# A change to a kernel

A Trainium2 kernel in raw Bass. Each change is traced through the code before it is run; then its result is given, and at the end why.

## The inputs

The reference program's inputs, by name, type and shape:

~~~text
x: float32 [128, 128, 256]
ctx_1024: float32 [128, 128, 256]
mask_1x1xSxS2_ik1: int32 [1, 1, 128, 128]
L0_attn_Wq: float32 [256, 256]
L0_attn_bq: float32 [256]
L0_attn_Wk: float32 [256, 256]
L0_attn_bk: float32 [256]
L0_attn_Wv: float32 [256, 256]
L0_attn_bv: float32 [256]
L0_attn_Wo: float32 [256, 256]
L0_attn_bo: float32 [256]
L0_xattn_wq_w: float32 [256, 256]
L0_xattn_wq_b: float32 [256]
L0_xattn_wk_w: float32 [256, 256]
L0_xattn_wk_b: float32 [256]
L0_xattn_wv_w: float32 [256, 256]
L0_xattn_wv_b: float32 [256]
L0_xattn_wo_w: float32 [256, 256]
L0_xattn_wo_b: float32 [256]
L0_ffn_W_fc: float32 [1024, 256]
L0_ffn_ln_w: float32 [1024]
L0_ffn_ln_b: float32 [1024]
L0_ffn_W_proj: float32 [256, 1024]
~~~

## The kernel

This version passes the check below. Parts that the changes do not touch are left out, as marked.

~~~python
from contextlib import ExitStack
import concourse.bass as bass
from concourse import mybir
F32, F16, BF16, I32 = mybir.dt.float32, mybir.dt.float16, mybir.dt.bfloat16, mybir.dt.int32
ALU = mybir.AluOpType
ACT = mybir.ActivationFunctionType
AX = mybir.AxisListType
P = 128
B, S, D = 128, 128, 256
H = 16
HD = D // H
F = 1024
G = 4
NG = B // G
T = G * S
KT = D // P
# ... lines 17 to 23 stand in the diff
BLOCKS = S // VW
WS = 8.0
SHIFT = WS * WS
EXP_SCALE = 1.0 / (HD ** 0.5 * SHIFT)
LN_EPS = 1e-5
GAMMA_EPS = 1e-6
MASKED = 1e-9
NEG = -1e30
# ... lines 32 to 39 stand in the diff
                 xWq, xbq, xWk, xbk, xWv, xbv, xWo, xbo, Wfc, lnw, lnb, Wp):
        self.x, self.ctx, self.mask = x, ctx, mask
        self.weights = [sWq, sWk, sWv, sWo, xWq, xWk, xWv, xWo]
        self.qk_biases = [sbq, sbk, xbq, xbk]
        self.v_biases, self.o_biases = [sbv, xbv], [sbo, xbo]
        self.Wfc, self.lnw, self.lnb, self.Wp = Wfc, lnw, lnb, Wp
class Shared:
    def __init__(self, sb):
        self.WT = sb("WT", [P, 8, 2, KT, D], F16)
        self.wfcT = sb("wfcT", [P, KT, F], F16)
        self.wpT = sb("wpT", [P, FT, D], F16)
        self.bcol = sb("bcol", [P, 4, KT])
        self.boB = sb("boB", [P, 2, D])
        self.lnwc = sb("lnwc", [P, FT])
        self.s2B = sb("s2B", [P, D])
        self.c2B = sb("c2B", [P, D])
        self.ident = sb("ident", [P, P])
        self.ident16 = sb("ident16", [P, P], F16)
        self.pick = sb("pick", [P, 2, P], BF16)
        self.sel = sb("sel", [P, FT // 2, KT], F16)
# ... lines 60 to 67 left out
    sb = lambda name, shape, dt=F32: stack.enter_context(nc.sbuf_tensor(name, shape, dt))
    ps = lambda name, shape, dt=F32: stack.enter_context(nc.psum_tensor(name, shape, dt))
    sem = lambda name: program.enter_context(nc.semaphore(name))
    return sb, ps, sem
def wait(engine, sem, count):
    if not isinstance(count, int) or count > 0:
        engine.wait_ge(sem, count)
# ... lines 75 to 77 left out
        sb, _, _ = allocators(nc, stack, stack)
# ... lines 79 to 153 left out
def setup(nc, program, ins, sh):
    WT, wfcT, wpT, bcol, boB, c2B, s2B = sh.WT, sh.wfcT, sh.wpT, sh.bcol, sh.boB, sh.c2B, sh.s2B
    ident, ident16, pick, mhalf = sh.ident, sh.ident16, sh.pick, sh.mhalf
    maskB, maskBT, maskcT, cntL, mfloor = sh.maskB, sh.maskBT, sh.maskcT, sh.cntL, sh.mfloor
    with ExitStack() as stack:
        sb, ps, sem = allocators(nc, stack, program)
# ... lines 160 to 162 left out
        wpT32 = sb("wpT32", [P, FT, D])
        lnb_col = sb("lnb_col", [P, FT])
        bv_col = sb("bv_col", [P, 2 * KT])
        bvB = sb("bvB", [P, 2, 2 * KT, P], F16)
        lnB = sb("lnB", [P, FT, P])
        ones = sb("ones", [P, P])
        asum = sb("asum", [P, 2])
        thr = sb("thr", [P, 2])
        nthr = sb("nthr", [P, 2])
        cntW = sb("cntW", [P, 1])
        imask = sb("imask", [P, S], I32)
        maskc = sb("maskc", [P, S])
        maskc2 = sb("maskc2", [P, 2, 2, HALF])
        ident2 = sb("ident2", [P, 2, 2, HALF])
        wnat = sb("wnat", [P, 8, KT, D])
        bank = ps("setup_bank", [P, 8, 512])
        w_in = [sem("w_in%d" % n) for n in range(8)]
        f_in, bias_in, lnb_in, lnw_in, mask_in = sem("f_in"), sem("bias_in"), sem("lnb_in"), sem("lnw_in"), sem("mask_in")
        zeroed, consts = sem("zeroed"), sem("consts")
        w_T, w_hi, w_lo = sem("w_T"), sem("w_hi"), sem("w_lo")
        abs_done, total_done, gamma_done, thr_done = sem("abs_done"), sem("total_done"), sem("gamma_done"), sem("thr_done")
        neg_done, tern_done = sem("neg_done"), sem("tern_done")
        fc_T, fc_out, pj_T, pj_out = sem("fc_T"), sem("fc_out"), sem("pj_T"), sem("pj_out")
# ... lines 186 to 192 stand in the diff
        def load_weights(sp):
            for n, w in enumerate(ORDER):
                sp.dma_start(wnat[:, w], ins.weights[w].rearrange("(m p) i -> p m i", p=P)).then_inc(w_in[n], 16)
            sp.dma_start(fnat[:, 0], ins.Wfc.rearrange("(t p) d -> p t d", p=P)).then_inc(f_in, 16)
            sp.dma_start(fnat[:, 1], ins.Wp.rearrange("(t p) h -> p t h", p=P)).then_inc(f_in, 16)
            sp.dma_start(lnb_col[:, :], ins.lnb.rearrange("(t p) -> p t", p=P), allow_slow_non_contiguous=True).then_inc(lnb_in, 16)
        def load_small(act):
            act.dma_start(imask[:, :], ins.mask[0, 0]).then_inc(mask_in, 16)
            for n, b in enumerate(ins.qk_biases):
                act.dma_start(bcol[:, n], b.rearrange("(m p) -> p m", p=P), allow_slow_non_contiguous=True).then_inc(bias_in, 16)
            for n, b in enumerate(ins.v_biases):
                act.dma_start(bv_col[:, n * KT:(n + 1) * KT], b.rearrange("(m p) -> p m", p=P), allow_slow_non_contiguous=True).then_inc(bias_in, 16)
            for n in range(2):
                act.dma_start(boB[:, n], ins.o_biases[n].partition_broadcast(P)).then_inc(bias_in, 16)
            act.dma_start(sh.lnwc[:, :], ins.lnw.rearrange("(t p) -> p t", p=P), allow_slow_non_contiguous=True).then_inc(lnw_in, 16)
        def constants(pool):
            nc.gpsimd.memset(sh.sel[:, :, :], 0.0).then_inc(zeroed, 1)
            for t in (ident, ident16):
# ... lines 211 to 215 left out
            pool.wait_ge(zeroed, 7)
            for t in (ident, ident16):
                nc.gpsimd.affine_select(out=t[:, :], in_=t[:, :], compare_op=ALU.not_equal, fill=1.0,
                                        base=0, pattern=[[-1, P]], channel_multiplier=1).then_inc(consts, 1)
            for r in range(2):
# ... lines 221 to 238 stand in the diff
                    for kt in range(KT):
                        last = nc.tensor.matmul(bank[:, 0, n * D:(n + 1) * D], bvB[:, a, n * KT + kt], WT[:, wo, wp, kt],
                                                start=(m == 0 and kt == 0), stop=(m == 2 and kt == KT - 1))
            last.then_inc(bo_mm, 1)
        def weights_high(act):
            for n, w in enumerate(ORDER):
                act.wait_ge(w_T, n + 1)
                nc.scalar.activation(WT[:, w, HI], bank[:, TURN[n], :].rearrange("p (k o) -> p k o", k=KT),
                                     ACT.Copy, scale=WS).then_inc(w_hi, 1)
            act.wait_ge(scaled, 1)
        def mask_parts(dve):
            dve.wait_ge(mask_in, 16)
            nc.vector.tensor_copy(maskc[:, :], imask[:, :]).then_inc(m_done, 1)
            dve.wait_ge(m_done, 1)
            nc.vector.tensor_scalar(maskc[:, :], maskc[:, :], 0.0, None, ALU.is_equal).then_inc(mc_done, 1)
            dve.wait_ge(mc_done, 1)
            nc.vector.tensor_reduce(cntW[:, :], maskc[:, :], AX.X, ALU.add).then_inc(cnt_done, 1)
            dve.wait_ge(consts, 2)
            for n in range(2):
                half = slice(HALF * n, HALF * (n + 1))
                nc.vector.tensor_copy(maskc2[:, n], maskc[:, half].unsqueeze(1).broadcast_to([P, 2, HALF]))
                nc.vector.tensor_copy(ident2[:, n], ident[:, half].unsqueeze(1).broadcast_to([P, 2, HALF])).then_inc(dup_done, 1)
# ... lines 261 to 272 stand in the diff
                nc.vector.scalar_tensor_tensor(WT[:, w, LO].rearrange("p k o -> p (k o)"), bank[:, TURN[n], :], WS,
                                               WT[:, w, HI].rearrange("p k o -> p (k o)"),
                                               ALU.mult, ALU.subtract).then_inc(w_lo, 1)
            dve.wait_ge(bo_mm, 1)
            nc.vector.scalar_tensor_tensor(boB[:, :, :].rearrange("p n d -> p (n d)"), bank[:, 0, :], 1.0 / WS,
                                           boB[:, :, :].rearrange("p n d -> p (n d)"), ALU.mult, ALU.add).then_inc(bo_done, 1)
        def ternary(dve):
            for n in range(2):
                half = slice(HALF * n, HALF * (n + 1))
                for h in range(2):
                    nc.vector.tensor_copy(pick[half, h, HALF * h:HALF * (h + 1)], ident[half, half])
            dve.wait_ge(cnt_done, 1)
            nc.vector.tensor_scalar(mfloor[:, :], cntW[:, :], 0.0, NEG, ALU.is_le, ALU.mult).then_inc(cnt_done, 1)
            for jq in range(4):
                for block in range(BLOCKS):
                    nc.vector.tensor_scalar(cntL[VW * jq:VW * (jq + 1), block:block + 1], cntW[VW * block:VW * (block + 1), :], WS, None,
                                            ALU.mult).then_inc(cnt_done, 1)
            dve.wait_ge(cnt_done, 2)
            nc.vector.tensor_scalar(mfloor[:, :], mfloor[:, :], MASKED * HD ** 0.5 * SHIFT, None, ALU.add).then_inc(cnt_done, 1)
            dve.wait_ge(m_mm, 1)
            nc.vector.tensor_copy(maskcT[:, :], bank[:, 5, 0:S])
            for n, to in enumerate((maskB, maskBT)):
                for h in range(2):
                    at = (2 * n + h) * S
# ... lines 297 to 299 left out
            nc.vector.tensor_scalar(thr[:, :], bank[:, 0, 0:2], 1.0 / (F * D), GAMMA_EPS, ALU.mult, ALU.add).then_inc(gamma_done, 1)
# ... lines 301 to 305 left out
            for n in range(2):
                nc.vector.tensor_scalar(neg[:, n], fnat[:, n], nthr[:, n:n + 1], None, ALU.is_lt).then_inc(neg_done, 1)
                dve.wait_ge(neg_done, n + 1)
                nc.vector.scalar_tensor_tensor(fnat[:, n], fnat[:, n], thr[:, n:n + 1], neg[:, n],
                                               ALU.is_gt, ALU.subtract).then_inc(tern_done, 1)
        def ternary_out(dve):
            for kt in range(KT):
                dve.wait_ge(fc_T, kt + 1)
                nc.vector.tensor_copy(wfcT[:, kt].rearrange("p (a h) -> p a h", a=2), bank[:, 2 * kt:2 * kt + 2, :]).then_inc(fc_out, 1)
        def mask_products(pe):
            pe.wait_ge(w_lo, 8)
            pe.wait_ge(dup_done, 2)
            nc.tensor.transpose(bank[:, 5, 0:S], maskc[:, :], ident[:, :])
            for n, (rows, cols) in enumerate(((ident2, maskc), (maskc2, ident))):
                for h in range(2):
                    at = (2 * n + h) * S
# ... lines 322 to 324 left out
            pe.wait_ge(bo_done, 1)
            nc.tensor.matmul(bank[:, 0, 0:2], ones[:, :], asum[:, :], start=True, stop=True).then_inc(total_done, 1)
# ... lines 327 to 351 left out
        def projection_out(act):
            for to in (wpT32, wpT):
                for half in range(2):
                    act.wait_ge(pj_T, half + 1)
                    nc.scalar.activation(to[:, 4 * half:4 * half + 4, :].rearrange("p (a t) d -> p a (t d)", a=2),
                                         bank[:, PROJECTION[half]:PROJECTION[half] + 2, :], ACT.Copy).then_inc(pj_out, 1)
# ... lines 358 to 387 left out
        prep.consts, prep.w_lo, prep.bo_done = consts, w_lo, bo_done
        return prep
class Chain:
    def __init__(self, name, sb, sem, first_weight):
# ... lines 392 to 394 left out
        self.which = 1 if self.cross else 0
# ... lines 396 to 405 left out
        self.qk = sb(n + "_qk", [P, 4, KT, T], F16)
        self.stk = sb(n + "_stk", [P, 2, 2, FT // 2, KT, T], F16)
        self.vals = sb(n + "_vals", [P, G * H * VC + VW - VC])
        self.mx = sb(n + "_mx", [P, G * H])
        self.negm = sb(n + "_negm", [P, G * H], F16)
        self.negmT = sb(n + "_negmT", [H, T], F16)
# ... lines 412 to 426 left out
        self.stacked = sem(n + "_stacked")
# ... lines 428 to 432 left out
        self.m_in = sem(n + "_m_in")
# ... lines 434 to 447 left out
def attention(nc, program, ins, sh, x2_dram, prep):
# ... lines 449 to 451 left out
    with ExitStack() as stack:
        sb, ps, sem = allocators(nc, stack, program)
# ... lines 454 to 465 left out
        ue = sb("ue", [P, BLOCKS, G, QUADS, HD + 1])
# ... lines 467 to 478 left out
        class Slot:
            def __init__(self, a, b, ga, gb, ra, rb):
                self.a, self.b, self.ga, self.gb, self.ra, self.rb = a, b, present(ga), present(gb), ra % 2, rb % 2
                self.go, self.gt = present(ga - 1), present(ga + 1)
                self.gq, self.gl = present(gb + 1), present(gb + 2)
        def slots(program, first, last):
            for n in range(first, last):
                i = n // 2 - 2
                program(Slot(crs, slf, i - 2, i, i, i) if n % 2 else Slot(slf, crs, i, i - 3, i, i + 1))
# ... lines 488 to 496 stand in the diff
                sp.dma_start(to.rearrange("p a b k s -> p (a b k) s"), split[:, :, :, :].rearrange("p a b d -> p (a b d)"),
                             transpose=True).then_inc(done, 16)
            def turn_context():
                if a.cross and s.gt is not None:
                    sp.wait_ge(cs_lo, s.gt + 1)
                    wait(sp, crs.v_mm, 2 * s.gt - 2)
                    turn(xs, chl[:, 1 - s.ra], c_turned)
            def turn_input():
                if s.gt is not None:
                    sp.wait_ge(a.xs_lo, s.gt + 1)
                    if a.cross:
                        wait(sp, crs.qk_mm, 4 * s.gt - 2)
                    else:
                        wait(sp, slf.v_mm, 2 * s.gt - 2)
                    turn(xs, a.xhl[:, (1 - s.ra) % a.rings], a.x_turned)
            def stacks(*blocks):
                if s.gq is not None:
                    for block in blocks:
                        stack_rows(sp, b, s.gq, 1 - s.rb, block)
            def load():
# ... lines 517 to 521 left out
                elif s.gt is not None and present(s.gt + 1) is not None:
# ... lines 523 to 525 left out
            def store():
                if a.cross and s.go is not None:
                    x2_group = x2_groups[s.go]
                    sp.wait_ge(crs.y_ready, s.go + 1)
                    sp.dma_start(x2_group, xn[:, :, :]).then_inc(stored, 16)
# ... lines 531 to 539 stand in the diff
            turn_input()
            stacks(2)
            maxima()
            store()
            load()
        def pool_slot(pool, s, bias_done=None):
            a, b = s.a, s.b
            def low(out, src, hi, hi_ready, lo_ready, count):
                pool.wait_ge(hi_ready, count)
                nc.gpsimd.tensor_tensor(out, src, hi, ALU.subtract).then_inc(lo_ready, 1)
            def low_outputs(ch, g, kt):
                if g is not None:
                    low(ahl[:, LO, kt], attT[:, kt], ahl[:, HI, kt], ch.a_hi, ch.a_lo, 2 * g + kt + 1)
            def low_context():
                if a.cross and s.gt is not None:
                    low(xs[:, LO], cin[:, :, :], xs[:, HI], cs_hi, cs_lo, s.gt + 1)
            def low_norm():
                if s.gt is not None:
                    low(xs[:, LO], xn[:, :, :], xs[:, HI], a.xs_hi, a.xs_lo, s.gt + 1)
            def residual():
                if s.go is not None:
                    pool.wait_ge(a.op_out, s.go + 1)
                    if not a.cross:
                        wait(pool, crs.xb_ready, s.go)
                    nc.gpsimd.tensor_tensor(xn[:, :, :] if a.cross else crs.src[:, :, :], xn[:, :, :], a.xb[:, 1 - s.ra],
                                            ALU.add).then_inc(a.y_ready, 1)
            def biased():
                if s.gt is not None:
# ... lines 568 to 571 left out
                    nc.gpsimd.tensor_tensor(a.xb[:, 1 - s.ra], a.src[:, :, :], sh.boB[:, a.which:a.which + 1, :].broadcast_to([P, G, D]),
                                            ALU.add).then_inc(a.xb_ready, 1)
            def deviations():
                if s.gl is not None:
                    pool.wait_ge(b.var_ready, s.gl + 1)
                    wait(pool, b.xn_ready, s.gl)
# ... lines 578 to 585 left out
            low_outputs(b, s.gb, 0)
            deviations()
        def act_slot(s):
            act = nc.scalar
            a, b = s.a, s.b
            def tile(n):
                if s.gq is not None:
                    act.wait_ge(b.qk_mm, 4 * s.gq + n + 1)
                    if n == 0:
                        wait(act, b.stacked, 16 * STACK_DMAS * s.gq)
                    act.activation(b.qk[:, 1 + n // 2, n % 2], pbank[:, n % 2], ACT.Identity,
                                   bias=sh.bcol[:, 2 * b.which + n // 2, n % 2:n % 2 + 1]).then_inc(b.qk_hi, 1)
            def exps(p):
                if s.gb is not None:
                    if p == 0 and s.go is not None:
                        act.wait_ge(a.pv_done, 4 * s.go + 4)
                    if p > 2 and p % 2:
                        act.wait_ge(b.pv_done, 4 * s.gb + (p - 3) // 2 + 1)
                    act.wait_ge(b.st_mm, 8 * s.gb + p + 1)
                    act.activation(prob[:, p % 3], ebank[:, :, :], ACT.Exp, scale=EXP_SCALE).then_inc(b.exp_done, 1)
            def split_outputs(ch, g, kt):
                if g is not None:
                    act.wait_ge(ch.aT_ready, 2 * g + kt + 1)
                    act.activation(ahl[:, HI, kt], attT[:, kt], ACT.Copy).then_inc(ch.a_hi, 1)
            def normalise(*batches):
                if s.gt is not None:
                    if 0 in batches:
                        act.wait_ge(a.nmr_ready, s.gt + 1)
                        if a.cross:
                            wait(act, slf.y_ready, s.gt + 1)
                        else:
                            wait(act, stored, 16 * s.gt - 64)
# ... lines 618 to 621 left out
            def split_norm():
                if s.gt is not None:
# ... lines 624 to 626 left out
                    else:
                        wait(act, crs.x_turned, 16 * s.gt - 32)
                    act.activation(xs[:, HI], xn[:, :, :], ACT.Copy).then_inc(a.xs_hi, 1)
            def split_context():
                if a.cross and s.gt is not None:
                    act.wait_ge(c_loaded, 16 * s.gt + 16)
                    act.wait_ge(slf.x_turned, 16 * min(s.gt + 3, NG) if isinstance(s.gt, int) else 16 * s.gt + 48)
                    act.activation(xs[:, HI], cin[:, :, :], ACT.Copy).then_inc(cs_hi, 1)
            def products_out():
                if s.go is not None:
# ... lines 637 to 639 left out
                    elif a.cross:
                        wait(act, slf.y_ready, min(s.go + 3, NG))
                        wait(act, stored, 16 * s.go)
                    else:
                        wait(act, stored, 16 * s.go - 32)
                    act.activation(xn[:, :, :].rearrange("p b d -> p (b d)"), pbank[:, :, :].rearrange("p a d -> p (a d)"),
                                   ACT.Copy, scale=1.0 / WS).then_inc(a.op_out, 1)
            def values_out(n):
                if s.ga is not None:
                    act.wait_ge(a.v_mm, 2 * s.ga + n + 1)
                    act.activation(a.vals[:, 2 * n * H * VC:2 * (n + 1) * H * VC].rearrange("p (a c) -> p a c", c=VC)[:, :, 0:HD],
                                   pbank[:, n].rearrange("p (a d) -> p a d", d=HD), ACT.Copy).then_inc(a.v_ready, 1)
# ... lines 652 to 658 stand in the diff
                    act.wait_ge(earg_ready, s.ga + 1)
                    act.activation(ew[:, :, :, :].rearrange("p t b q -> p (t b q)"), ew[:, :, :, :].rearrange("p t b q -> p (t b q)"), ACT.Exp, scale=HD ** -0.5).then_inc(ew_ready, 1)
            split_context()
            tile(0)
            tile(1)
# ... lines 664 to 683 left out
        def dve_slot(s):
            dve = nc.vector
            a, b = s.a, s.b
            def maximum(m):
                if s.ga is not None:
                    dve.wait_ge(a.s_mm, 8 * s.ga + m + 1)
# ... lines 690 to 692 left out
            def tile(n):
                if s.gq is not None:
                    dve.wait_ge(b.qk_hi, 4 * s.gq + n + 1)
                    dve.scalar_tensor_tensor(b.qk[:, 3 * (n // 2), n % 2], pbank[:, n % 2],
                                             sh.bcol[:, 2 * b.which + n // 2, n % 2:n % 2 + 1],
                                             b.qk[:, 1 + n // 2, n % 2], ALU.add, ALU.subtract).then_inc(b.qk_lo, 1)
            def masked_values():
                if s.gb is not None and b.cross:
                    dve.wait_ge(ew_ready, s.gb + 1)
                    dve.tensor_tensor(ue[:, :, :, :, HD].rearrange("p t b q -> p t (b q)"), ew[:, :, :, :].rearrange("p t b q -> p t (b q)"),
                                      sh.cntL[:, :].unsqueeze(2).broadcast_to([P, BLOCKS, G * QUADS]), ALU.mult).then_inc(ecnt_ready, 1)
                    for n in range(2):
                        dve.wait_ge(u_mm, 2 * s.gb + n + 1)
# ... lines 706 to 709 left out
            def outputs(ch, g, qd):
                if g is None:
                    return
                if qd:
                    dve.wait_ge(ch.ao_ready, 4 * g + qd)
                elif s.go is not None:
                    dve.wait_ge(a.ao_ready, 4 * s.go + 4)
                dve.wait_ge(ch.pv_done, 4 * g + qd + 1)
                dve.transpose(obank[:, 1], obank[:, 0]).then_inc(ch.o_turned, 1)
                dve.wait_ge(ch.o_turned, 4 * g + qd + 1)
                o = obank[:, 1].rearrange("p (b t c) -> p b t c", b=G, t=BLOCKS)[:, :, :, 0:HD + 1]
                if ch.cross:
# ... lines 722 to 724 left out
                    dve.tensor_tensor(o, o, ue[:, :, :, qd, :].rearrange("p t b c -> p b t c"), ALU.add).then_inc(ch.den_ready, 1)
                    dve.wait_ge(ch.den_ready, 4 * g + qd + 1)
                num, den = o[:, :, :, 0:HD], o[:, :, :, HD]
                recs = rec[:, qd].rearrange("p (b t) -> p b t", b=G)
                dve.reciprocal(recs, den).then_inc(ch.rec_ready, 1)
                dve.wait_ge(ch.rec_ready, 4 * g + qd + 1)
                kt, side = divmod(qd, 2)
                to = att[:, kt].rearrange("p (b t c) -> p b t c", b=G, t=BLOCKS)[:, :, :, HD * side:HD * (side + 1)]
                dve.tensor_tensor(to, num, recs.unsqueeze(3).broadcast_to([P, G, BLOCKS, HD]), ALU.mult).then_inc(ch.ao_ready, 1)
            def turn_att(ch, g, kt):
                if g is not None:
                    dve.wait_ge(ch.ao_ready, 4 * g + 2 * kt + 2)
                    dve.transpose(attT[:, kt], att[:, kt]).then_inc(ch.aT_ready, 1)
            def negate():
                if s.ga is not None:
                    dve.wait_ge(a.max_done, 8 * s.ga + 8)
# ... lines 741 to 744 left out
            def masked_arguments():
                if s.ga is not None and a.cross:
                    dve.wait_ge(m_turned, s.ga + 1)
                    dve.tensor_scalar(ew[:, :, :, :].rearrange("p t b q -> p (t b q)"), sbank[:, 1, 0:BLOCKS * G * QUADS], 0.0, MASKED * HD ** 0.5, ALU.min, ALU.add).then_inc(earg_ready, 1)
            def moments():
                if s.gl is not None:
# ... lines 751 to 762 left out
                    wait(dve, b.nmr_ready, s.gl)
# ... lines 764 to 776 left out
            outputs(b, s.gb, 0)
            maximum(4)
            maximum(5)
            outputs(b, s.gb, 1)
            turn_att(b, s.gb, 0)
            maximum(6)
            outputs(b, s.gb, 2)
# ... lines 784 to 787 left out
        def pe_slot(s):
            pe = nc.tensor
            a, b = s.a, s.b
            def add_mask(bank, mask):
                for h in range(2):
                    for r in range(2):
                        rows = slice(HALF * r, HALF * (r + 1))
                        pe.matmul(bank[:, r].rearrange("p (b s) -> p b s", b=G), sh.pick[rows, h], mask[rows, h].unsqueeze(1).broadcast_to([HALF, G, S]), start=(h == 0), stop=False, skip_group_check=True)
            def scores(m):
                if s.ga is None:
                    return
                g, eight = divmod(m, 2)
                if m == 0:
                    pe.wait_ge(a.stacked, 16 * STACK_DMAS * (s.ga + 1))
                    if a.cross:
                        pe.wait_ge(slf.mT_out, min(s.ga + 3, NG) if isinstance(s.ga, int) else s.ga + 3)
                    else:
                        wait(pe, crs.mT_out, s.ga - 2)
                        wait(pe, earg_ready, s.ga - 2)
                else:
                    pe.wait_ge(a.max_done, 8 * s.ga + m)
                if a.cross:
# ... lines 810 to 816 stand in the diff
            def shifted(p):
# ... lines 818 to 824 stand in the diff
                    pe.wait_ge(ue_ready, 2 * s.gb + 2)
                if b.cross:
# ... lines 827 to 833 stand in the diff
            def weighted(qd):
                if s.gb is None:
                    return
                pe.wait_ge(b.exp_done, 8 * s.gb + 2 * qd + 2)
                if qd:
                    pe.wait_ge(b.o_turned, 4 * s.gb + qd)
                elif s.go is not None:
                    pe.wait_ge(a.o_turned, 4 * s.go + 4)
                else:
# ... lines 843 to 849 stand in the diff
            def tile(n):
                if s.gq is None:
                    return
                if n == 0:
                    pe.wait_ge(b.x_turned, 16 * (s.gq + 1))
                    if s.gq == 0 and not b.cross:
                        pe.wait_ge(prep.w_lo, 8)
                if n < 2:
                    if s.gb is not None:
                        pe.wait_ge(b.v_ready, 2 * s.gb + n + 1)
                    elif s.ga is not None:
                        pe.wait_ge(a.qk_lo, 4 * s.ga + 4)
                else:
                    pe.wait_ge(b.qk_lo, 4 * s.gq + n - 1)
                if n == 2 and b.cross:
                    pe.wait_ge(c_turned, 16 * (s.gq + 1))
                moving = chl[:, 1 - s.rb] if n > 1 and b.cross else b.xhl[:, (1 - s.rb) % b.rings]
                for k, (part, wp) in enumerate(SPLITS):
                    for kt in range(KT):
                        last = pe.matmul(pbank[:, n % 2].rearrange("p (b s) -> p b s", b=G), sh.WT[:, (b.wq, b.wk)[n // 2], wp, kt, n % 2 * P:(n % 2 + 1) * P],
                                         moving[:, part, :, kt, :], start=(k == 0 and kt == 0), stop=(k == 2 and kt == KT - 1))
# ... lines 871 to 877 left out
            def products(*batches):
                if s.go is None:
                    return
                for g in batches:
                    if g == 0:
                        pe.wait_ge(a.a_lo, 2 * s.go + 2)
                        if s.gq is not None:
                            pe.wait_ge(b.qk_lo, 4 * s.gq + 4)
# ... lines 886 to 888 left out
            def values(*batches):
                if s.ga is None:
                    return
                for g in batches:
                    if g == 0:
                        if s.go is not None:
                            pe.wait_ge(a.op_out, s.go + 1)
                        elif s.gq is not None:
                            pe.wait_ge(b.qk_lo, 4 * s.gq + 4)
                    tokens = chl[:, s.ra] if a.cross else a.xhl[:, s.ra]
                    last = token_product(a.wv, g, lambda part, g, kt: tokens[:, part, g, kt, :])
                    if g % 2:
                        last.then_inc(a.v_mm, 1)
            def turn_maxima():
                if s.ga is None:
                    return
                pe.wait_ge(a.negm_ready, s.ga + 1)
                for g in range(G):
                    last = pe.transpose(sbank[0:H, 0, g * S // 2:(g + 1) * S // 2].bitcast(F16), a.negm[:, g * H:(g + 1) * H], sh.ident16[:, :])
                last.then_inc(a.mT_ready, 1)
                if a.cross:
                    for jq in range(4):
                        for block in range(BLOCKS):
                            at = block * G * QUADS
                            last = pe.matmul(sbank[VW * jq:VW * (jq + 1), 1, at:at + G * QUADS], sh.ident16[:, VW * block:VW * (block + 1)],
                                             a.negm[:, :].rearrange("p (b r q c) -> p r c b q", r=2, q=QUADS, c=2)[:, jq % 2, jq // 2], start=True, stop=True, skip_group_check=True)
                    last.then_inc(m_turned, 1)
            def masked_values():
                if s.ga is None or not a.cross:
                    return
# ... lines 919 to 925 stand in the diff
                    if block % 2:
                        last.then_inc(u_mm, 1)
            tile(0)
            tile(1)
            scores(0)
# ... lines 931 to 962 left out
        def prime_queries(dve, ring, consts):
            dve.wait_ge(consts, 4)
            dve.tensor_copy(slf.stk[:, ring, 1], sh.sel[:, :, :].unsqueeze(3).broadcast_to([P, FT // 2, KT, T])).then_inc(primed, 1)
        def prime(dve, ch):
            dve.memset(ch.vals[:, G * H * VC:], 0.0).then_inc(primed, 1)
            dve.memset(ch.vals[:, 0:G * H * VC].rearrange("p (a c) -> p a c", c=VC)[:, :, HD:VC], WS).then_inc(primed, 1)
        def prime_cross(dve):
            for ring in range(2):
                dve.tensor_copy(crs.stk[:, ring, 1], sh.sel[:, :, :].unsqueeze(3).broadcast_to([P, FT // 2, KT, T])).then_inc(primed, 1)
# ... lines 972 to 978 left out
def ffn(nc, program, sh, x2_dram, out, before):
# ... lines 980 to 984 left out
    with ExitStack() as stack:
        sb, ps, sem = allocators(nc, stack, program)
# ... lines 987 to 1027 left out
        def sp_body(sp, i):
            for half in range(2):
                k = 2 * i + half
                n = k + 1
                if here(n):
                    sp.wait_ge(xlo_ready, n + 1)
                    wait(sp, h_mm, 8 * (n - 1))
# ... lines 1035 to 1044 left out
        def pool_body(i):
            pool = nc.gpsimd
            for half in range(2):
                k = 2 * i + half
                n, q = k + 1, k - 1
                if here(n):
# ... lines 1051 to 1053 left out
                    wait(pool, xn_ready, 2 * n)
                    pool.tensor_tensor(rstd[:, :], ve[:, :], sh.mhalf[:, :], ALU.pow).then_inc(rstd_ready, 1)
                if here(q):
# ... lines 1057 to 1059 left out
                    wait(pool, y_ready, 4 * (q - 1))
                    pool.tensor_tensor(hrstd[:, 1 - half], hve[:, :], sh.mhalf[:, :], ALU.pow).then_inc(hrstd_ready, 1)
                if here(n):
                    pool.wait_ge(xhi_ready, n + 1)
                    pool.tensor_tensor(xs[:, LO], xn[:, :, :], xs[:, HI], ALU.subtract).then_inc(xlo_ready, 1)
# ... lines 1065 to 1068 left out
                if here(n):
                    pool.wait_ge(xlo_ready, n + 1)
                    wait(pool, base_ready, n - 1)
                    pool.tensor_tensor(xc[:, 1 - half], src[:, 1 - half], sh.c2B[:, :].unsqueeze(1).broadcast_to([P, G, D]),
                                       ALU.add).then_inc(xc_ready, 1)
        def act_body(i):
            act = nc.scalar
            for half in range(2):
                k = 2 * i + half
                n, q = k + 1, k - 1
                for s in range(STEPS):
                    if here(q):
                        act.wait_ge(gT_ready, 8 * q + s + 1)
                        wait(act, y_mm, 8 * (q - 1) + s + 1)
                        if s == 0 and isinstance(q, int) and q == 0:
                            act.wait_ge(before.stored, 16 * NG)
                        act.activation(ghl[:, HI, s], tbk[:, TURN_BANK[s]], ACT.Copy, scale=sh.lnwc[:, s:s + 1]).then_inc(ghi_ready, 1)
                    if here(k):
                        act.wait_ge(h_mm, 8 * k + s + 1)
                        if s == 0:
                            wait(act, gT_ready, 8 * (k - 1))
                            wait(act, hmv_ready, 4 * (k - 1))
                        act.activation(hid[:, half, s // 2, s % 2 * HF:(s % 2 + 1) * HF], hbk[:, s % 2], ACT.Gelu).then_inc(hid_ready, 1)
                    if s in (2, 3) and here(n):
                        if s == 2:
                            act.wait_ge(nmr_ready, n + 1)
                            wait(act, xlo_ready, n)
# ... lines 1096 to 1098 left out
                    if s == 3 and here(n):
                        act.wait_ge(xn_ready, 2 * (n + 1))
                        wait(act, x_turned, 16 * n)
                        act.activation(xs[:, HI], xn[:, :, :], ACT.Copy).then_inc(xhi_ready, 1)
                    if s == 3 and here(q):
                        act.wait_ge(hnmr_ready, q + 1)
                        wait(act, stored[1 - half], 16 * (q // 2) if isinstance(q, int) else 16 * (i - 1 + half))
# ... lines 1106 to 1108 left out
        def dve_body(i):
# ... lines 1110 to 1117 left out
            for half in range(2):
                k = 2 * i + half
                n, q, f = k + 1, k - 1, k - 2
                for s in range(STEPS):
# ... lines 1122 to 1143 left out
                    if s == 2 and here(q):
                        dve.wait_ge(hrstd_ready, q + 1)
                        wait(dve, shift_ready, q)
                        dve.scalar_tensor_tensor(hnmr[:, :], hmv[:, 1 - half, :, 0], -1.0, hrstd[:, 1 - half], ALU.mult, ALU.mult).then_inc(hnmr_ready, 1)
                    if here(q):
                        dve.wait_ge(ghi_ready, 8 * q + s + 1)
                        dve.scalar_tensor_tensor(ghl[:, LO, s], tbk[:, TURN_BANK[s]], sh.lnwc[:, s:s + 1], ghl[:, HI, s],
                                                 ALU.mult, ALU.subtract).then_inc(glo_ready, 1)
# ... lines 1152 to 1155 left out
        def pe_body(i):
            pe = nc.tensor
            def second(q, t):
                pe.wait_ge(glo_ready, 8 * q + t + 1)
                for b in range(G):
                    if t == 0 and b % 2 == 0:
                        wait(pe, y_ready, 4 * (q - 1) + b + 2)
# ... lines 1163 to 1167 left out
            for half in range(2):
                k = 2 * i + half
                n, q, f = k + 1, k - 1, k - 2
                for s in range(STEPS):
                    if here(q):
                        if s == 0:
                            pe.wait_ge(hid_ready, 8 * (q + 1))
                        wait(pe, glo_ready, 8 * q + s - (2 if s > 2 else (5 if s == 2 else 1)))
# ... lines 1176 to 1180 left out
                    if here(k):
                        if s == 0:
                            pe.wait_ge(x_turned, 16 * (k + 1))
                        wait(pe, hid_ready, 8 * k + s - 1)
# ... lines 1185 to 1227 left out
~~~

## The check

Each version is built for the chip and then run in the instruction-level simulator with its race detector on. The run must end, and the outputs must be finite and agree with the reference within bounds. A version can fail by a data race, a semaphore race, a deadlock, NaN or inf, wrong values, a read of memory that it has not written, or a refusal by the build. The simulator fills memory that was never written with NaN and refuses most reads of bytes that still belong to an earlier tile.

## Change 1, to the kernel above

~~~diff
--- before.py
+++ after.py
@@ -17,7 +17,7 @@
 FT = F // P
 PAIRS = H // 2
 HALF = 64
-STACK = 3 * HD
+STEP = HALF // HD
 QUADS = H // 4
 VW = 32
 VC = HD + 1
@@ -32,8 +32,7 @@
 HI, LO = 0, 1
 SPLITS = ((HI, HI), (LO, HI), (HI, LO))
 SQ, SK, SV, SO, XQ, XK, XV, XO = range(8)
-STACK_DMAS = 3 * FT
-SHIFTED = STACK + FT
+STACK_DMAS = 3 * FT // 2 + 1
 PREPARED = 18944
 class Inputs:
     def __init__(self, x, ctx, mask, sWq, sbq, sWk, sbk, sWv, sbv, sWo, sbo,
@@ -186,7 +185,7 @@
         lnb_done, c2_mm, c2_done = sem("lnb_done"), sem("c2_mm"), sem("c2_done")
         dup_done, m_mm, m_out = sem("dup_done"), sem("m_mm"), sem("m_out")
         m_done, mc_done, cnt_done = sem("m_done"), sem("mc_done"), sem("cnt_done")
-        scaled, bv_split, bo_mm, bo_done = sem("scaled"), sem("bv_split"), sem("bo_mm"), sem("bo_done")
+        scaled, bv_turned, bv_split, bo_mm, bo_done = sem("scaled"), sem("bv_turned"), sem("bv_split"), sem("bo_mm"), sem("bo_done")
         ORDER = (SQ, SK, SO, XO, SV, XQ, XK, XV)
         TURN = (6, 7, 0, 1, 2, 3, 4, 5)
         PROJECTION = (6, 0)
@@ -221,18 +220,25 @@
                 if r:
                     pool.wait_ge(consts, 3)
                 nc.gpsimd.affine_select(out=sh.sel[:, :, :], in_=sh.sel[:, :, :], compare_op=ALU.not_equal, fill=SHIFT,
-                                        base=-(HALF * r + STACK), pattern=[[-1, FT // 2], [-FT // 2, KT]],
+                                        base=-(HALF * r + STEP - 1), pattern=[[-2 * STEP, FT // 2], [-STEP * FT, KT]],
                                         channel_multiplier=1).then_inc(consts, 1)
         def turn_weights(pe):
             pe.wait_ge(consts, 2)
             for n, w in enumerate(ORDER):
+                if n == 1:
+                    pe.wait_ge(bias_in, 16 * 8)
+                    nc.tensor.matmul(bank[:, TURN[7], 0:2 * KT], ident[:, :].rearrange("p (s j d) -> p j s d", s=2, j=4), bv_col[:, :],
+                                     start=True, stop=True).then_inc(bv_turned, 1)
+                elif n == 7:
+                    pe.wait_ge(bv_split, 2)
                 pe.wait_ge(w_in[n], 16)
                 for mt in range(KT):
                     for kt in range(KT):
-                        last = nc.tensor.transpose(bank[:, TURN[n], kt * D + mt * P:kt * D + (mt + 1) * P],
-                                                   wnat[:, w, mt, kt * P:(kt + 1) * P], ident[:, :])
+                        features = wnat[:, w, mt, kt * P:(kt + 1) * P]
+                        if w in (SO, XO):
+                            features = features.rearrange("p (s j d) -> p j s d", s=2, j=4)
+                        last = nc.tensor.transpose(bank[:, TURN[n], kt * D + mt * P:kt * D + (mt + 1) * P], features, ident[:, :])
                 last.then_inc(w_T, 1)
-            pe.wait_ge(bv_split, 2)
             pe.wait_ge(w_lo, 4)
             for n, wo in enumerate((SO, XO)):
                 for m, (a, wp) in enumerate(SPLITS):
@@ -261,12 +267,13 @@
         def weights_low(dve):
             dve.wait_ge(bias_in, 16 * 8)
             nc.vector.tensor_scalar(bcol[:, :, :], bcol[:, :, :], WS, None, ALU.mult).then_inc(scaled, 1)
+            dve.wait_ge(bv_turned, 1)
             for c in range(2 * KT):
-                last = nc.vector.tensor_copy(bvB[:, HI, c], bv_col[:, c:c + 1].broadcast_to([P, P]))
+                last = nc.vector.tensor_copy(bvB[:, HI, c], bank[:, TURN[7], c:c + 1].broadcast_to([P, P]))
             last.then_inc(bv_split, 1)
             dve.wait_ge(bv_split, 1)
             for c in range(2 * KT):
-                last = nc.vector.tensor_tensor(bvB[:, LO, c], bv_col[:, c:c + 1].broadcast_to([P, P]), bvB[:, HI, c], ALU.subtract)
+                last = nc.vector.tensor_tensor(bvB[:, LO, c], bank[:, TURN[7], c:c + 1].broadcast_to([P, P]), bvB[:, HI, c], ALU.subtract)
             last.then_inc(bv_split, 1)
             for n, w in enumerate(ORDER):
                 dve.wait_ge(w_hi, n + 1)
@@ -488,9 +495,12 @@
         def stack_rows(sp, ch, g, ring, block):
             parts, done, count = ((slice(1, 3), ch.qk_hi, 4), (slice(0, 3, 2), ch.qk_lo, 2), (slice(1, 4, 2), ch.qk_lo, 4))[block]
             sp.wait_ge(done, 4 * g + count)
-            for j in range(FT):
-                rows, to = slice(HD * j, HD * j + HD), HALF * (j // 2 % 2) + HD * block
-                sp.dma_start(ch.stk[to:to + HD, ring, :, 2 * (j % 2) + j // 4], ch.qk[rows, parts]).then_inc(ch.stacked, 16)
+            for j in range(FT // 2):
+                rows = slice(2 * HD * j, 2 * HD * (j + 1))
+                sp.dma_start(ch.stk[block::STEP, ring, :, j], ch.qk[rows, parts]).then_inc(ch.stacked, 16)
+            if block == 0:
+                sp.dma_start(ch.stk[STEP - 1::2 * STEP, ring, 0].rearrange("p j k t -> p (j k) t"),
+                             ch.stk[2 * STEP - 1::2 * STEP, ring, 1, 0, 0:1].broadcast_to([H, FT, T])).then_inc(ch.stacked, 16)
         def sp_slot(sp, s):
             a, b = s.a, s.b
             def turn(split, to, done):
@@ -531,9 +541,8 @@
             def maxima():
                 if s.ga is not None:
                     sp.wait_ge(a.mT_out, s.ga + 1)
-                    for r in range(2):
-                        sp.dma_start(a.stk[HALF * r + STACK:HALF * r + SHIFTED, s.ra, 0].rearrange("p j k t -> p (j k) t"),
-                                     a.negmT[FT * r:FT * (r + 1), :].unsqueeze(1).broadcast_to([FT, FT, T])).then_inc(a.m_in, 16)
+                    sp.dma_start(a.stk[STEP - 1::2 * STEP, s.ra, 0].rearrange("p j k t -> p (j k) t"),
+                                 a.negmT[:, :].unsqueeze(1).broadcast_to([H, FT, T])).then_inc(a.m_in, 16)
             turn_context()
             stacks(0)
             stacks(1)
@@ -652,7 +661,7 @@
             def maxima_in():
                 if s.ga is not None:
                     act.wait_ge(a.mT_ready, s.ga + 1)
-                    wait(act, a.m_in, 32 * s.ga)
+                    wait(act, a.m_in, 16 * s.ga)
                     act.activation(a.negmT[:, :], sbank[0:H, 0, 0:T // 2].bitcast(F16), ACT.Copy).then_inc(a.mT_out, 1)
             def masked_weights():
                 if a.cross and s.ga is not None:
@@ -810,7 +819,7 @@
                     add_mask(sbank, sh.maskB)
                 for j in range(4):
                     for r in range(2):
-                        rows = slice(HALF * r, HALF * r + STACK)
+                        rows = slice(HALF * r, HALF * (r + 1))
                         last = pe.matmul(sbank[:, r, j * S:(j + 1) * S], a.stk[rows, s.ra, 0, j, eight, g * S:(g + 1) * S],
                                          a.stk[rows, s.ra, 1, j, eight, g * S:(g + 1) * S], start=not a.cross, stop=True, skip_group_check=True)
                 last.then_inc(a.s_mm, 1)
@@ -818,7 +827,7 @@
                 if s.gb is None:
                     return
                 if p == 0:
-                    pe.wait_ge(b.m_in, 32 * (s.gb + 1))
+                    pe.wait_ge(b.m_in, 16 * (s.gb + 1))
                 if p:
                     pe.wait_ge(b.exp_done, 8 * s.gb + p)
                 elif b.cross:
@@ -827,7 +836,7 @@
                     add_mask(ebank, sh.maskBT)
                 for g in range(G):
                     for r in range(2):
-                        rows = slice(HALF * r, HALF * r + SHIFTED)
+                        rows = slice(HALF * r, HALF * (r + 1))
                         last = pe.matmul(ebank[:, r, g * S:(g + 1) * S], b.stk[rows, s.rb, 1, p % 4, p // 4, g * S:(g + 1) * S],
                                          b.stk[rows, s.rb, 0, p % 4, p // 4, g * S:(g + 1) * S], start=not b.cross, stop=True, skip_group_check=True)
                 last.then_inc(b.st_mm, 1)
@@ -843,7 +852,7 @@
                     wait(pe, b.o_turned, 4 * s.gb)
                 for g in range(G):
                     for jq in range(4):
-                        at = (g * H + 8 * (qd // 2) + 2 * jq + qd % 2) * VC
+                        at = (g * H + 4 * qd + jq) * VC
                         last = pe.matmul(obank[VW * jq:VW * (jq + 1), 0, g * S:(g + 1) * S], b.vals[:, at:at + VW],
                                          prob[:, (2 * qd + jq // 2) % 3, jq % 2, g * S:(g + 1) * S], start=True, stop=True, skip_group_check=True)
                 last.then_inc(b.pv_done, 1)
@@ -919,7 +928,7 @@
                 pe.wait_ge(a.v_ready, 2 * s.ga + 2)
                 for block in range(BLOCKS):
                     for jq in range(4):
-                        heads = a.vals[:, 0:G * H * VC].rearrange("p (b k j s c) -> p j (b k) s c", b=G, k=KT, s=2, c=VC)[:, jq, :, :, 0:HD]
+                        heads = a.vals[:, 0:G * H * VC].rearrange("p (b k s j c) -> p j (b k) s c", b=G, k=KT, s=2, c=VC)[:, jq, :, :, 0:HD]
                         at = block % 2 * D
                         last = pe.matmul(ebank[VW * jq:VW * (jq + 1), block // 2, at:at + D], sh.maskcT[:, VW * block:VW * (block + 1)],
                                          heads, start=True, stop=True, skip_group_check=True)
~~~

### Trace

1. Inventory, in diff order.
- Constants: `STEP = HALF // HD` = 4; `STACK`, `SHIFTED` go; `STACK_DMAS` = 3*8//2+1 = 13 (was 24).
- New semaphore `bv_turned`.
- `sel` pattern: rows move to 64r+3+8j+32kt.
- `turn_weights`: a permuting matmul into bank 5, a permuted transpose for SO and XO, and the `bv_split` wait moved to n == 7.
- `weights_low`: reads bank 5 columns 0..3 instead of `bv_col`.
- `stack_rows`: four strided DMAs per block, plus one more for block 0.
- `maxima`: one DMA; `m_in` counts 16 per group.
- `scores` and `shifted`: contract 64 rows (were 48 and 56).
- `weighted` and `masked_values`: new head order.

2. Selector. `base=-(HALF * r + STEP - 1)`, pattern steps -8 and -32: the fill lands where p = 64r+3+8j+32kt. First p = 3, last p = 64+3+24+32 = 123. The maxima DMA writes 3::8, that is p = 3+8i for i = 0..15, from `negmT` row i. Matching gives i = 8r+4kt+j. The old rule, 64r+48+j+4kt from row 8r+(j+4kt), gave the same index, so the order of `negm` columns is kept.

3. Head order. Slot j of `stk` takes `qk` rows 32j..32j+31, and row d goes to partition 4d+block, so half r = d//16 and head = 8kt+2j+r. In `weighted`, p = 2qd+jq//2 and r = jq%2, so head = 8(qd//2)+4(qd%2)+2(jq//2)+jq%2 = 4qd+jq. For qd=3, jq=2: p=7, kt=1, slot 3, r=0, head 14 = 4*3+2. The new `at` agrees. `masked_values` with (b k s j c) gives 8k+4s+j, which is also 4qd+jq.

4. Output weights. `att` puts qd at `HD * side`, and the 32-wide transpose puts head 4qd+jq at partition 32jq+16side+d of `attT[:, kt]`. Its natural feature is 64side+16jq+d. The rearrangement "p (s j d) -> p j s d" of `wnat` sends 64s+16j+d to 32j+16s+d, as needed. The bias matmul with permuted `ident` does the same: a matmul computes lhsT.T @ rhs, so row 32j+16s+d of bank 5 receives `bv_col` row 64s+16j+d.
The three-dimensional stationary pattern has a single partition step. The Trainium skill's page on SBUF describes operands as up to 4-D patterns with partitions from dim 0, which this fits.

5. Bank 5 order. Could the transposes of n=7 overwrite the biases early? `elif n == 7: pe.wait_ge(bv_split, 2)` holds them until both DVE loops have ended. DVE waits `bv_turned`, which PE raises at n=1 after `bias_in` 128; 4+2+2 = 8 DMAs supply 128. PE at n=1 waits for nothing from DVE, so no cycle arises. The later bo matmuls keep the wait by queue position. Each DVE instruction has one PSUM input. This part holds.

6. Counts. Per group 3*4+1 = 13 DMAs raise `stacked`, so the wait for 16*13*(ga+1) = 208 at ga=0 is exact. `m_in`: one DMA, 16; `shifted` waits 16 at gb=0 and `maxima_in` waits 16*ga. All three agree.

7. The extra DMA. Scores now read row 3::8 of side 0, where the earlier group of that ring left its maxima. The block 0 DMA copies from side 1 rows 7::8, where `sel` is zero, to side 0 rows 3::8. Its shapes are [16, 8, T] on both sides. Side 1 rows 7::8 come from `prime_queries` and `prime_cross`; no stack DMA rewrites them. The waits on `primed` are in lines left out. Zero before maxima: PE waits on `stacked` before scores, and scores lead through `max_done`, `negm_ready`, `mT_ready` and `mT_out` to the maxima DMA, so that pair is ordered.

8. Does every row of the 64-row contraction have a writer on side 0? At r=0 the rows are 0..63.
- Rows 0,4,8..: block 0. Rows 1,5..: block 1. Rows 2,6..: block 2.
- Rows 3,11,19..59: the zero DMA, later the maxima.
- Rows 7,15,23..63: p mod 8 = 7. The stack DMAs reach only residues 0, 1, 2 mod 4; `STEP - 1::2 * STEP` skips 7; the priming copies write `stk[:, ring, 1]`, side 1 only.

So 16 partitions of side 0 have no printed writer.

9. Who reads them? `a.stk[rows, s.ra, 0, j, eight, ...]` with `rows = slice(HALF * r, HALF * (r + 1))` is the stationary operand of the first `scores(0)`; `shifted` reads them as its moving operand. Side 1 holds zero in those rows, but zero times NaN is NaN, so the zero is no protection. The earlier code stopped at row 48 for scores and 56 for shifted, both covered by its DMAs, so it had no use for a side 0 fill.

10. Could unseen code fill them? The rest of the priming (lines 972 to 978) and the start of the slots are left out; the diff leaves them unchanged. If `stk` lies on bytes that setup used, the rows hold another tensor's data; if not, they were never written.

11. Remaining places. The strided DMA destinations step partitions in dim 0, and free dims stay inside the row. `add_mask` uses `pick` halves independently of `stk`. The masked-argument matmul picks index 8r+2q+c with r=jq%2, c=jq//2; with q=qd this equals 8r+4kt+slot, so it stays correct.

12. Weighing. The permutations, counts and bank reuse close. The remaining fault is met at the first `scores(0)`, on every schedule: side 0 rows 7 mod 8 are read with no printed write. A fill in unseen lines would rescue it. The forecast is a read of unwritten or stale SBUF.

Verdict before the run: it reads memory that it has not written, or goes out of bounds (chance of passing: 27 in 100).

### Result

The version was refused by the build.

~~~text
AssertionError: matmul: the stationary operand (lhsT) lowers to [[128, 128], [16, 4], [64, 2], [1, 16]], which must be a [K, M] pattern with exactly one free dimension (got 4 dims including the partition dim); slice or rearrange lhsT so its free dims merge (the compiler back end: "RHS AP can only have one free dimension")
  line 1234, in kernel: decoder_layer_kernel(nc, Inputs(*aps), out)
  line 140, in decoder_layer_kernel: @block.tensor
  line 142, in _: prep.turn_weights(pe)
  line 230, in turn_weights: nc.tensor.matmul(bank[:, TURN[7], 0:2 * KT], ident[:, :].rearrange("p (s j d) -> p j s d", s=2, j=4), bv_col[:, :],
~~~

## Trying a fix

The message refuses the bias matmul in `turn_weights`: its stationary operand, `ident` seen as "p (s j d) -> p j s d", lowers to free dims [16, 4], [64, 2], [1, 16]. Steps 64, 16 and 1 in that order cannot merge, and only one free dim is allowed. Step 4 wrongly accepted this. The permuted `features` for SO and XO make the same slip, since a transpose is in.T @ identity. Feature 64s+16j+d must reach partition 32j+16s+d without a permuted stationary view. Reordering SO, XO and the value biases while they are loaded supplies it without another tensor. Steps 8 and 9 found a separate fault: side 0 rows 7 mod 8 have no printed writer. A second zero DMA per group fills them, so `STACK_DMAS` becomes 14.

~~~diff
--- before.py
+++ after.py
@@ -33,5 +33,5 @@
 SPLITS = ((HI, HI), (LO, HI), (HI, LO))
 SQ, SK, SV, SO, XQ, XK, XV, XO = range(8)
-STACK_DMAS = 3 * FT // 2 + 1
+STACK_DMAS = 3 * FT // 2 + 2
 PREPARED = 18944
 class Inputs:
@@ -192,5 +192,13 @@
         def load_weights(sp):
             for n, w in enumerate(ORDER):
-                sp.dma_start(wnat[:, w], ins.weights[w].rearrange("(m p) i -> p m i", p=P)).then_inc(w_in[n], 16)
+                if w not in (SO, XO):
+                    sp.dma_start(wnat[:, w], ins.weights[w].rearrange("(m p) i -> p m i", p=P)).then_inc(w_in[n], 16)
+                    continue
+                for m in range(KT):
+                    for kt in range(KT):
+                        for s in range(2):
+                            at = kt * P + HALF * s
+                            sp.dma_start(wnat[:, w, m, kt * P:(kt + 1) * P].rearrange("p (j s d) -> p j s d", j=4, s=2)[:, :, s],
+                                         ins.weights[w][m * P:(m + 1) * P, at:at + HALF].rearrange("p (j d) -> p j d", j=4)).then_inc(w_in[n], 16)
             sp.dma_start(fnat[:, 0], ins.Wfc.rearrange("(t p) d -> p t d", p=P)).then_inc(f_in, 16)
             sp.dma_start(fnat[:, 1], ins.Wp.rearrange("(t p) h -> p t h", p=P)).then_inc(f_in, 16)
@@ -201,5 +209,9 @@
                 act.dma_start(bcol[:, n], b.rearrange("(m p) -> p m", p=P), allow_slow_non_contiguous=True).then_inc(bias_in, 16)
             for n, b in enumerate(ins.v_biases):
-                act.dma_start(bv_col[:, n * KT:(n + 1) * KT], b.rearrange("(m p) -> p m", p=P), allow_slow_non_contiguous=True).then_inc(bias_in, 16)
+                for s in range(2):
+                    for j in range(4):
+                        to, at = VW * j + HD * s, HALF * s + HD * j
+                        act.dma_start(bv_col[to:to + HD, n * KT:(n + 1) * KT], b.rearrange("(m p) -> p m", p=P)[at:at + HD, :],
+                                      allow_slow_non_contiguous=True).then_inc(bias_in if s == 1 and j == 3 else bv_turned, 16)
             for n in range(2):
                 act.dma_start(boB[:, n], ins.o_biases[n].partition_broadcast(P)).then_inc(bias_in, 16)
@@ -226,18 +238,11 @@
             pe.wait_ge(consts, 2)
             for n, w in enumerate(ORDER):
-                if n == 1:
-                    pe.wait_ge(bias_in, 16 * 8)
-                    nc.tensor.matmul(bank[:, TURN[7], 0:2 * KT], ident[:, :].rearrange("p (s j d) -> p j s d", s=2, j=4), bv_col[:, :],
-                                     start=True, stop=True).then_inc(bv_turned, 1)
-                elif n == 7:
-                    pe.wait_ge(bv_split, 2)
-                pe.wait_ge(w_in[n], 16)
+                pe.wait_ge(w_in[n], 16 * (2 * KT * KT if w in (SO, XO) else 1))
                 for mt in range(KT):
                     for kt in range(KT):
-                        features = wnat[:, w, mt, kt * P:(kt + 1) * P]
-                        if w in (SO, XO):
-                            features = features.rearrange("p (s j d) -> p j s d", s=2, j=4)
-                        last = nc.tensor.transpose(bank[:, TURN[n], kt * D + mt * P:kt * D + (mt + 1) * P], features, ident[:, :])
+                        last = nc.tensor.transpose(bank[:, TURN[n], kt * D + mt * P:kt * D + (mt + 1) * P],
+                                                   wnat[:, w, mt, kt * P:(kt + 1) * P], ident[:, :])
                 last.then_inc(w_T, 1)
+            pe.wait_ge(bv_split, 2)
             pe.wait_ge(w_lo, 4)
             for n, wo in enumerate((SO, XO)):
@@ -268,11 +273,11 @@
             dve.wait_ge(bias_in, 16 * 8)
             nc.vector.tensor_scalar(bcol[:, :, :], bcol[:, :, :], WS, None, ALU.mult).then_inc(scaled, 1)
-            dve.wait_ge(bv_turned, 1)
+            dve.wait_ge(bv_turned, 16 * 14)
             for c in range(2 * KT):
-                last = nc.vector.tensor_copy(bvB[:, HI, c], bank[:, TURN[7], c:c + 1].broadcast_to([P, P]))
+                last = nc.vector.tensor_copy(bvB[:, HI, c], bv_col[:, c:c + 1].broadcast_to([P, P]))
             last.then_inc(bv_split, 1)
             dve.wait_ge(bv_split, 1)
             for c in range(2 * KT):
-                last = nc.vector.tensor_tensor(bvB[:, LO, c], bank[:, TURN[7], c:c + 1].broadcast_to([P, P]), bvB[:, HI, c], ALU.subtract)
+                last = nc.vector.tensor_tensor(bvB[:, LO, c], bv_col[:, c:c + 1].broadcast_to([P, P]), bvB[:, HI, c], ALU.subtract)
             last.then_inc(bv_split, 1)
             for n, w in enumerate(ORDER):
@@ -500,6 +505,7 @@
                 sp.dma_start(ch.stk[block::STEP, ring, :, j], ch.qk[rows, parts]).then_inc(ch.stacked, 16)
             if block == 0:
-                sp.dma_start(ch.stk[STEP - 1::2 * STEP, ring, 0].rearrange("p j k t -> p (j k) t"),
-                             ch.stk[2 * STEP - 1::2 * STEP, ring, 1, 0, 0:1].broadcast_to([H, FT, T])).then_inc(ch.stacked, 16)
+                for row in (STEP - 1, 2 * STEP - 1):
+                    sp.dma_start(ch.stk[row::2 * STEP, ring, 0].rearrange("p j k t -> p (j k) t"),
+                                 ch.stk[2 * STEP - 1::2 * STEP, ring, 1, 0, 0:1].broadcast_to([H, FT, T])).then_inc(ch.stacked, 16)
         def sp_slot(sp, s):
             a, b = s.a, s.b
~~~

Every stationary operand printed now has one free dim. Each output weight arrives in 8 DMAs, so PE waits for 128. The value biases give 14 increments of 16 to `bv_turned`, 224, and two to `bias_in`, which still totals 128. Bank 5 is free of biases. All 64 rows of side 0 are written. Risks are a left-out literal count of `stacked`, and hidden ordering of the zero source against priming; both seem moderate. Chance of passing: 68 in 100.

The patched version passed the check.

The pass confirms that the stationary operands build and that the longer counts agree; it was not run on a chip. The patch removes the refused operand. It gives up the bias matmul through bank 5 and the permuted transposes, and the loads reorder the data instead. The row fill was not tested alone, and repeats zeros in every group though, by the printed lines, one per ring of each chain would do. "Steps 64, 16 and 1 in that order" is false: the lowered order is 16, 64, 1. With their counts 2, 4 and 16, steps 64, 16 and 1 in that order would merge into one dim of 128; the order 16, 64, 1 does not.

## Why change 1 failed

The rule that decides the case comes from the message: the stationary operand needs one free dim, whatever the view's values would compute. Before the change, the bias matmul did not exist, `bvB` was filled from `bv_col`, and every transpose in `turn_weights` took a plain slice of `wnat`. The tensor engine page gives a transpose as in.T @ identity, so `features` would be stationary too and likely refused; no run reached it.

On a chip. The build refuses this version, so no program exists and nothing reaches a chip.

The trace in hindsight. Step 4 went wrong. It passed the operand because it "has a single partition step" and fits the 4-D patterns of the SBUF page. That page gives the general form of an operand; the message sets a narrower form for the stationary one. The same step checked the permuted transposes for values only, not for which operand the data becomes.

Step 12 ranked the first `scores(0)` as the first failure, although a build refusal precedes any execution.

The missing writers of steps 8 to 10 were not reached by the first run, and no run tested them alone. Lines left out could fill those rows, as step 10 says, so the try's "found a separate fault" goes further than the printed lines and the runs show. The count in step 8 is right by the printed lines: 16 partitions of side 0, residue 7 mod 8, have no printed writer. The patched version fills them with the second pass of `for row in (STEP - 1, 2 * STEP - 1):`.

To carry over. When a change permutes a matmul or transpose operand by a rearranged view, write out the lowered [step, count] pairs and check that the stationary operand merges to one free dim. A general limit of 4-D patterns does not settle what one operand role accepts.
